# A change to a kernel

A Trainium2 kernel in raw Bass. Each change is traced through the code before it is run; then its result is given, and at the end why.

## The inputs

From the reference program:

~~~python
kernel_name = 'mk_prb_d4_jaxref_r8_6595e9'
~~~

The reference program's inputs, by name, type and shape:

~~~text
L0_attn_z: float32 [8, 256, 128]
L0_attn_wq: float32 [128, 64]
L0_attn_wk: float32 [128, 64]
L0_attn_wv: float32 [128, 64]
L0_attn_fcq_w: float32 [64, 1024]
L0_attn_fcq_b: float32 [1024]
L0_attn_fck_w: float32 [64, 1024]
L0_attn_fck_b: float32 [1024]
L0_attn_fcv_w: float32 [64, 1024]
L0_attn_fcv_b: float32 [1024]
L0_attn_fco_w: float32 [1024, 128]
L0_attn_fco_b: float32 [128]
L0_ffn_ln_g: float32 [128]
L0_ffn_ln_b: float32 [128]
L0_ffn_w_qkv_l: float32 [128, 1536]
L0_ffn_w_out_l: float32 [512, 128]
L0_ffn_null_q: float32 [128]
L0_ffn_rt_q: float32 [1, 128]
L0_ffn_rt_kv: float32 [1, 128]
L0_ffn_rms_g: float32 [128]
L0_ffn_w_q_h: float32 [128, 512]
L0_ffn_w_kv_h: float32 [128, 8, 128]
L0_ffn_null_kv: float32 [2, 8, 64]
L0_ffn_w_out_h: float32 [512, 128]
L1_attn_Wq: float32 [256, 128]
L1_attn_Wk: float32 [256, 128]
L1_attn_Wv: float32 [1024, 128]
L1_attn_Wk_enc: float32 [256, 128]
L1_attn_Wv_enc: float32 [1024, 128]
L1_attn_Wout: float32 [128, 1024]
L1_ffn_w_router: float32 [8, 128]
L1_ffn_w1: float32 [8, 128, 176]
L1_ffn_w2: float32 [8, 176, 128]
L1_ffn_w3: float32 [8, 128, 176]
L2_attn_w_qkv: float32 [384, 128]
L2_attn_w_proj: float32 [128, 128]
L2_attn_b_proj: float32 [128]
L2_ffn_Wr: float32 [128, 8]
L2_ffn_W1: float32 [8, 128, 512]
L2_ffn_W2: float32 [8, 512, 128]
L3_attn_W_in: float32 [512, 128]
L3_attn_conv_w: float32 [256, 1, 4]
L3_attn_conv_b: float32 [256]
L3_attn_W_x: float32 [33, 256]
L3_attn_A_log: float32 [256, 16]
L3_attn_D_param: float32 [256]
L3_attn_W_dt: float32 [256, 1]
L3_attn_b_dt: float32 [256]
L3_attn_W_out: float32 [128, 256]
L3_ffn_qweights: int32 [6, 128, 128]
L3_ffn_scales: float32 [6, 128, 8]
L3_ffn_biases: float32 [6, 128]
L3_ffn_lora_a: float32 [6, 32, 128]
L3_ffn_lora_b: float32 [6, 128, 32]
L3_ffn_ln_gamma: float32 [3, 128]
L3_ffn_ln_beta: float32 [3, 128]
~~~

## The kernel

This version passes the check below. Parts that the changes do not touch are left out, as marked.

~~~python
from contextlib import ExitStack, contextmanager
import numpy as np
import concourse.bass as bass
from concourse import mybir
F32 = mybir.dt.float32
I32 = mybir.dt.int32
BF16 = mybir.dt.bfloat16
ALU = mybir.AluOpType
ACT = mybir.ActivationFunctionType
AXX = mybir.AxisListType.X
BATCH, SEQ, DIM = 8, 256, 128
P = 128
TOKENS = BATCH * SEQ
TILES = TOKENS // P
SUB = SEQ // P
CHUNK = 512
CHUNKS = TOKENS // CHUNK
CT = CHUNK // P
LN_EPS = 1e-5
HEADS = 16
HD = 64
PAIRS = HEADS // 2
# ... lines 23 to 33 left out
QUADS = 4
# ... lines 35 to 37 left out
SLOTS = P * SLOT_TILES
SLOT_WIDTH = P + 2
# ... lines 40 to 44 left out
PART_ROWS = 32
# ... lines 46 to 62 left out
        self.engine, self.sem, self.n = engine, sem, 0
    def add(self, instruction):
        instruction.then_inc(self.sem, 1)
        self.n += 1
        return self.n
    def wait(self):
        self.engine.wait_ge(self.sem, self.n)
def keep_running(nc, k, into, times):
    for _ in range(times):
        nc.tensor.matmul(k.psum[into][:, :], k.ident[:, :], k.ident[:, :].unsqueeze(1).to_broadcast([P, CT, P]), start=True, stop=True)
def bank(k, i):
    return k.psum[i]
def layer_norm_stage(nc, k, loads=(), router=None):
    with signals(nc, "weights_loaded", "dve_step", "moments_ready", "rstd_ready", "tile_normed", "group_turned", "group_saved", "router_loaded", "logits_made", "logits_saved") as s:
# ... lines 77 to 139 left out
PAIR_BUF, PAIR_TBUF = 3, 2
# ... lines 141 to 150 stand in the diff
    for g in range(SEQS, GROUPS):
# ... lines 152 to 155 left out
def layer0_jobs(units):
# ... lines 157 to 166 stand in the diff
        if kind == "heavy":
            early[u - 2].append(("heavy_pairs", g, i))
# ... lines 169 to 176 stand in the diff
            late[first - 6].append(("keys", g, 0))
            late[first - 5].append(("values", g, 0))
            continue
        first_heavy = units.index((g, "heavy", 0))
        for i, job in enumerate((0, 2, 1, 3) if first_heavy > first else (1, 3, 0, 2)):
# ... lines 182 to 188 left out
def layer0_stage(nc, k, w, loads):
# ... lines 190 to 193 left out
    before, early, late = layer0_jobs(units)
# ... lines 195 to 209 stand in the diff
    def saved_count(job):
# ... lines 211 to 225 left out
    def out_place(u):
        g, kind, i = units[u]
# ... lines 228 to 230 left out
    def heads_in_turn(u):
# ... lines 232 to 239 stand in the diff
    def out_weights(g, p):
        return w.wo_folded[:, p, :] if not is_ffn(g) else w.wo_l[:, p, :]
    def value(g, h, kt):
        if not is_ffn(g):
# ... lines 244 to 253 stand in the diff
        def wait_made(engine, job):
            engine.wait_ge(s.job_made, number[job] + 1)
        with nc.Block() as block:
            @block.sync
            def _(sp):
                x = k.dram["x"]
# ... lines 260 to 270 stand in the diff
                    sp.dma_start(dst, src).then_inc(s.weights_loaded, 16)
# ... lines 272 to 277 stand in the diff
                sp.dma_start(w.scores_all[:, :, :].rearrange("p b n -> p (b n)"),
                             k.scratch.rearrange("b n -> (b n)").partition_broadcast(P)).then_inc(s.spread, 16)
# ... lines 280 to 288 stand in the diff
                        nc.gpsimd.tensor_scalar(weights[:, 0, :], weights[:, 0, :], HD ** -0.5, None, ALU.mult).then_inc(s.scaled, 1)
                def weigh_null():
                    pool.wait_ge(s.scaled, 1)
                    nc.gpsimd.tensor_tensor(w.null_product, w.qkv_h[:, 0, :], w.null_row, ALU.mult).then_inc(s.null_weighted, 1)
                def cast_mask():
                    nc.gpsimd.tensor_copy(k.window_rows[:, :], k.window_f32[:, 0:P]).then_inc(s.mask_cast, 1)
                    nc.gpsimd.tensor_copy(k.window_cols[:, :], k.window_f32[:, P:P + 2 * SEQ]).then_inc(s.mask_cast, 1)
                def add_bias(q):
                    pool.wait_ge(s.bias_summed, 1)
# ... lines 298 to 311 stand in the diff
                        wait_made(pool, ("gather", SEQS + q - 2, 0))
# ... lines 313 to 334 left out
                for u in range(SEQS * PAIRS + 1):
# ... lines 336 to 340 left out
                        scale_weights()
# ... lines 342 to 351 stand in the diff
                    choose(q)
            @block.tensor
            def _(pe):
                def do(job):
# ... lines 356 to 359 left out
                    elif OPENING[n] in OPENING[:n]:
                        wait_saved(pe, before[OPENING.index(OPENING[n])])
                    if what == "x_turn":
                        pe.wait_ge(s.x_normed, CT * (i + 1))
# ... lines 364 to 375 stand in the diff
                        for j in range(4):
# ... lines 377 to 395 stand in the diff
                    elif what == "bias":
                        pe.wait_ge(s.weights_loaded, 16 * len(more_loads))
# ... lines 398 to 401 left out
                    elif what == "logits":
# ... lines 403 to 414 stand in the diff
                            pe.wait_ge(s.scaled, 2)
                        src = w.xlT if is_ffn(g) else k.xnT
# ... lines 417 to 430 left out
                    elif what == "heavy_keys":
                        last = nc.tensor.matmul(jb[:, 0:SEQ], w.qkv_h[:, 1, P * (2 * i + 1):P * (2 * i + 2)], w.xrT[:, tokens(g)], start=True, stop=True)
# ... lines 433 to 443 stand in the diff
                    elif what == "null_scores":
                        if g == SEQS:
                            pe.wait_ge(s.null_weighted, 2)
                        wait_saved(pe, ("gather", g, 0))
# ... lines 448 to 464 left out
                def scores(u):
                    g, kind, i = units[u]
# ... lines 467 to 523 left out
                def add_to_output(u):
# ... lines 525 to 534 left out
                    for t in range(SUB):
                        cols = slice(P * t, P * (t + 1))
# ... lines 537 to 540 left out
                def scatter(g):
# ... lines 542 to 545 left out
                    for t in range(SUB):
                        cols = slice(P * t, P * (t + 1))
                        last = nc.tensor.matmul(k.psum[YB][:, cols], w.chosen_T[:, g % 3, cols], w.y_heavy[:, g % 2, :], start=(opens and t == 0),
                                                stop=(closes and t == SUB - 1))
# ... lines 550 to 557 stand in the diff
                    if u < U:
# ... lines 559 to 573 left out
            def _(act):
                def root(c):
                    tiles = slice(CT * c, CT * (c + 1))
                    act.wait_ge(s.variance_ready, c + 1)
                    nc.scalar.activation(k.rstd[:, tiles], k.rms[:, tiles], ACT.Sqrt).then_inc(s.rstd_ready, 1)
                def do(job):
# ... lines 580 to 586 left out
                    elif what == "query_turn":
# ... lines 588 to 598 stand in the diff
                        ins = nc.scalar.activation(k.values[:, g % 2, i // 2, CHUNK:2 * CHUNK], jb[:, :], ACT.Copy, scale=k.route_w[:, 2, n:n + 1])
# ... lines 600 to 630 left out
                def save_out(u):
                    act.wait_ge(s.values_weighed, u + 1)
                    nc.scalar.activation(k.outT[:, units[u][0] % 2, out_place(u), :], k.psum[OB][:, 0:SEQ], ACT.Copy).then_inc(s.out_saved, 1)
                def descend(i):
                    act.wait_ge(s.route_dve, i + 1)
                    nc.scalar.activation(k.route_exp[:, :], k.route_arg[:, :], ACT.Exp, accum_out=k.route_sum[:, :]).then_inc(s.act_step, 1)
# ... lines 637 to 646 stand in the diff
                for u in steps:
# ... lines 648 to 661 left out
            def _(dve):
                step = Steps(dve, s.dve_step)
                def chunk_statistics(c):
                    dve.wait_ge(x_loaded[c], 16)
                    tiles = range(CT * c, CT * (c + 1))
                    for t in tiles:
                        step.add(nc.vector.bn_stats(k.stats[:, t, :], k.x[:, t, :]))
                    step.wait()
                    for t in tiles:
                        step.add(nc.vector.bn_aggr(k.moments[:, t, :], k.stats[:, t, :]))
                    step.wait()
                    cols = slice(CT * c, CT * (c + 1))
                    step.add(nc.vector.tensor_scalar(k.rstd[:, cols], k.moments[:, cols, 1], LN_EPS, None, ALU.add))
                    step.wait()
                    nc.vector.reciprocal(k.rms[:, cols], k.rstd[:, cols]).then_inc(s.variance_ready, 1)
                def chunk_norm(c):
                    dve.wait_ge(s.rstd_ready, c + 1)
                    for t in range(CT * c, CT * (c + 1)):
                        nc.vector.tensor_scalar(k.xn[:, t, :], k.x[:, t, :], k.moments[:, t, 0:1], k.rstd[:, t:t + 1],
                                                ALU.subtract, ALU.mult).then_inc(s.x_normed, 1)
# ... lines 682 to 691 left out
                def add_output(g):
                    q = g % SEQS
                    tile, yb = q * SUB, k.psum[YB]
                    rows = k.x[:, tile:tile + SUB, :]
# ... lines 696 to 709 left out
                def do(job):
                    what, g, i = job
                    if by_act(job):
                        return
# ... lines 714 to 720 stand in the diff
                        for n, dst in enumerate((k.queryT[:, i, :], k.keysT[:, i, :])):
                            ins = nc.vector.tensor_copy(dst, jb[:, SEQ * n:SEQ * (n + 1)])
                    elif what == "keys":
                        ins = nc.vector.tensor_copy(k.yT[:, g % 2, :], jb[:, 0:SEQ])
# ... lines 725 to 750 stand in the diff
                        ins = nc.vector.tensor_copy(k.values[:, g % 2, i // 2, 0:CHUNK], jb[:, :])
                    elif what == "route_turn":
                        ins = nc.vector.tensor_copy(k.route_cols[:, :, :, :].rearrange("p a t r -> p (a t r)"), jb[:, 0:4 * 16])
                    elif what == "values":
                        made = jb[:, 0:SUB * P].rearrange("p (t n) -> p t n", t=SUB)
                        nc.vector.tensor_copy(k.values[:, g % 2, :, 0:HD], made[:, :, 0:HD])
                        ins = nc.vector.tensor_tensor(w.row_term[:, g % 2, :, :], made[:, :, HD:HD + HEADS], w.row_base[:, :].unsqueeze(1).to_broadcast([P, SUB, HEADS]), ALU.add)
                    else:
# ... lines 759 to 767 left out
                def negmax(u):
                    dve.wait_ge(s.scores_ready, u + 1)
                    for j in heads_in_turn(u):
                        src = k.psum[score_bank(u, j)][:, :].rearrange("p (t n) -> p t n", t=SUB)
# ... lines 772 to 823 left out
                    nc.vector.tensor_copy(k.outT[:, units[u][0] % 2, out_place(u), :], k.psum[OB][:, 0:SEQ]).then_inc(s.out_saved, 1)
# ... lines 825 to 838 stand in the diff
# ... lines 839 to 842 left out
                    if u in out_steps:
# ... lines 844 to 851 stand in the diff
                        dve.wait_ge(s.null_weighted, 1)
                        nc.vector.reduce_sum(w.null_w[:, :], w.null_product.rearrange("p (h e) -> p h e", e=HD), AXX).then_inc(s.null_weighted, 1)
# ... lines 854 to 1022 left out
    pre, early, late = [[[] for _ in range(QUADS * BATCH + 9)] for _ in range(3)]
    before = [("straight", 0, 0), ("swapped", 0, 0), ("straight", 0, 1), ("swapped", 0, 1)]
# ... lines 1025 to 1043 left out
    before, pre, early, late = narrow_jobs()
# ... lines 1045 to 1063 left out
        def wait_saved(engine, job):
            engine.wait_ge(s.job_saved, number[job] + 1)
        def wait_made(engine, job):
            engine.wait_ge(s.job_made, number[job] + 1)
# ... lines 1068 to 1176 left out
                            last = nc.tensor.matmul(ring_bank(("turned", g), j)[:, SEQ * kt:SEQ * (kt + 1)],
                                                    key_set(g)[rows_of(j), P * kt:P * (kt + 1)], k.shifted_query[rows_of(j), n // 2, :], start=True, stop=True)
# ... lines 1179 to 1311 left out
        jobs = [(0, 0, ("query_keys", q, 0)), (0, 1, ("enc_keys", q, 0)), (1, 0, ("values", q, 0)), (1, 1, ("values", q, 1)), (2, 0, ("values", q, 2)),
                (2, 1, ("values", q, 3)), (3, 0, ("enc_values", q, 0)), (3, 1, ("query_keys", q, 1))]
        for step, slot, job in jobs:
# ... lines 1315 to 1330 left out
    before, slots = taylor_jobs()
# ... lines 1332 to 1337 left out
        return job[0] in ("values", "enc_values", "y_turn")
# ... lines 1339 to 1346 left out
        def wait_saved(engine, job):
            engine.wait_ge(s.act_saved_job if by_act(job) else s.dve_saved_job, saved_count(job))
        def wait_made(engine, job):
            engine.wait_ge(s.job_made, number[job] + 1)
# ... lines 1351 to 1468 left out
                def do(job):
                    what, q, i = job
                    if not by_act(job):
                        return
                    wait_made(act, job)
                    jb = job_bank(job)
                    if what == "values":
                        if q >= 2 and i == 0:
                            act.wait_ge(s.weighed, 2 * QUADS * (q - 1))
                        t, half = i // 2, i % 2
                        ins = nc.scalar.activation(w.values1[:, q % 2, t, PAIRS * half:PAIRS * (half + 1), 0:HD], jb[:, :].rearrange("p (h d) -> p h d", d=HD),
                                                   ACT.Copy)
                    elif what == "enc_values":
                        nc.scalar.activation(w.v_enc[0:L1_ENC, q % 2, :, 0:HD], jb[0:L1_ENC, :].rearrange("p (o d) -> p o d", d=HD), ACT.Copy)
                        ins = nc.scalar.activation(w.v_enc[L1_ENC:P, q % 2, :, V1:V1 + HD], jb[L1_ENC:P, :].rearrange("p (o d) -> p o d", d=HD), ACT.Copy)
                    else:
                        if q >= 2 and i == 0:
                            wait_made(act, ("output", q - 2, 0))
                        ins = nc.scalar.activation(k.outT[:, q % 2, 2 * i:2 * i + 2, :].rearrange("p o n -> p (o n)"), jb[:, :], ACT.Copy)
                    ins.then_inc(s.act_saved_job, 1)
# ... lines 1489 to 1517 left out
                def do(job):
                    what, q, i = job
                    if by_act(job):
                        return
                    wait_made(dve, job)
                    jb = job_bank(job)
                    if what == "counts":
                        ins = nc.vector.tensor_copy(k.count_parts[:, :], jb[:, 0:2 * P])
                    elif what == "query_keys":
                        if q >= 2:
                            dve.wait_ge(s.scores_ready, QUADS * (q - 1))
                        for one in range(2):
                            nc.vector.tensor_scalar(w.query[:, q % 2, 2 * i + one, :], jb[:, 0:SEQ], k.head16[:, one:one + 1], None, ALU.mult)
                        ins = nc.vector.tensor_copy(w.kT[:, q % 2, i, :], jb[:, SEQ:2 * SEQ])
                    elif what == "enc_keys":
                        if q >= 2:
                            dve.wait_ge(s.scores_ready, QUADS * (q - 1))
                        ins = nc.vector.tensor_copy(w.k_encT[:, q % 2, :, :].rearrange("p c n -> p (c n)"), jb[:, 0:2 * L1_ENC])
                    else:
                        rows = k.x[:, SUB * q:SUB * (q + 1), :]
                        ins = nc.vector.tensor_tensor(rows, rows, jb[:, 0:SEQ].rearrange("p (t n) -> p t n", t=SUB), ALU.add)
                    ins.then_inc(s.dve_saved_job, 1)
# ... lines 1540 to 1584 left out
    for dst, name in w.expert_loads:
# ... lines 1586 to 2131 left out
                def root(i):
                    tiles = couple_tiles(i)
                    act.wait_ge(s.moments_ready, i + 1)
                    nc.scalar.activation(k.rstd[:, tiles], k.rstd[:, tiles], ACT.Sqrt).then_inc(s.rstd_ready, 1)
# ... lines 2136 to 2238 left out
def layer3(nc, k, d, out):
    with ExitStack() as held:
        def sb(name, shape, dt=F32):
            return held.enter_context(nc.sbuf_tensor(name, shape, dt))
# ... lines 2243 to 2251 left out
        loads = [(w.w_in[:, :], d["w_in3"]), (w.conv_w[:, :, :], d["conv_w"]), (w.conv_b[:, :], d["conv_b"]), (w.w_x[:, :, :], d["w_x"]),
# ... lines 2253 to 2266 left out
        with ExitStack() as ffn:
# ... lines 2268 to 2270 left out
            w.shift = ffn.enter_context(nc.sbuf_tensor("shift", [P, TILES], F32))
            quantised_ffn_stage(nc, k, w, out)
def layer0(nc, k, d):
    with ExitStack() as held:
# ... lines 2275 to 2301 stand in the diff
    w.silu = flat[:, 2 * CHUNK:2 * CHUNK + 2 * L1_H].rearrange("p (i n) -> p i n", i=2)
    w.row_T = flat[:, 3 * CHUNK:3 * CHUNK + 2 * P].rearrange("p (i n) -> p i n", i=2)
    w.flags = flat[:, 3 * CHUNK + 2 * P:3 * CHUNK + 2 * P + SLOT_TILES]
    values = k.values[:, :, :, :].rearrange("p i t n -> p (i t n)")
# ... lines 2306 to 2311 left out
        def sb(name, shape):
            return held.enter_context(nc.sbuf_tensor(name, shape, F32))
# ... lines 2314 to 2327 left out
        loads = [(dst, d[name]) for dst, name in (
            (w.w_q[:, :], "w_q1"), (w.w_k[:, :], "w_k1"), (w.w_k_enc[:, :], "w_k_enc1"), (w.w_v[:, :], "w_v1"), (w.w_v_enc[:, :], "w_v_enc1"),
            (w.w_out[:, :, :], "w_out1"), (w.causal[:, :], "causal"), (k.counting[:, :], "counting"), (k.routing[:, :], "routing"))]
        layer_norm_stage(nc, k, loads, router=(w.router[:, :], d["router1"]))
        taylor_attention_stage(nc, k, w)
        sparse_experts_stage(nc, k, w, True)
def layer2(nc, k, d):
    with ExitStack() as held:
        def sb(name, shape):
            return held.enter_context(nc.sbuf_tensor(name, shape, F32))
# ... lines 2338 to 2344 left out
        loads = [(w.w_rot[:, :, :], d["w_rot"]), (w.w_v[:, :], d["w_v2"]), (w.wo[:, :], d["wo2"]), (w.obias[:, :], d["obias2"].partition_broadcast(P)), (w.head_rows[:, :], d["head_rows"])]
        layer_norm_stage(nc, k, loads, router=(w.router[:, :], d["router2"]))
        narrow_attention_stage(nc, k, w)
        sparse_experts_stage(nc, k, w, False)
def build(nc, d, out):
    with ExitStack() as held:
        def sb(name, shape, dt=F32):
            return held.enter_context(nc.sbuf_tensor(name, shape, dt))
        k = Names(
            dram=d, slots_1=nc.dram_tensor("slots_1", (SLOTS, SLOT_WIDTH), F32, kind="Internal").ap(),
            slots_2=nc.dram_tensor("slots_2", (SLOTS, SLOT_WIDTH), F32, kind="Internal").ap(),
# ... lines 2356 to 2361 stand in the diff
            logits=sb("logits", [16, SEQ]), logit_max=sb("logit_max", [16, 1]), neg_a=sb("neg_a", [16, 1]), floor_m=sb("floor_m", [16, 1]),
# ... lines 2363 to 2419 left out
def lay_out(i):
    z = np.zeros
    f = np.float32
    a = {}
# ... lines 2424 to 2438 stand in the diff
    a["wv0"] = i["L0_attn_wv"]
# ... lines 2440 to 2447 left out
    for h in range(PAIRS):
        rows = slice(HD * (h % 2), HD * (h % 2 + 1))
# ... lines 2450 to 2462 left out
        for half in range(2):
# ... lines 2464 to 2474 left out
    scale = np.array([L2_D ** -0.5, 1.0])[None, :, None]
# ... lines 2476 to 2502 left out
    for turn, half, n, j, one in np.ndindex(2, 2, 2, 4, 2):
# ... lines 2504 to 2543 left out
~~~

## The check

Each version is built for the chip and then run in the instruction-level simulator with its race detector on. The run must end, and the outputs must be finite and agree with the reference within bounds. A version can fail by a data race, a semaphore race, a deadlock, NaN or inf, wrong values, a read of memory that it has not written, or a refusal by the build. The simulator fills memory that was never written with NaN and refuses most reads of bytes that still belong to an earlier tile.

## Change 1, to the kernel above

~~~diff
--- before.py
+++ after.py
@@ -141,10 +141,10 @@
 PBUF = 4
 SEQS = BATCH
 GROUPS = 2 * SEQS
-DESCENT_FROM = 6
+DESCENT_FROM = 8
 DESCENT_LAST = DESCENT_FROM + DESCENTS - 1
 ROUTE = Names(scores=DESCENT_LAST, weights=DESCENT_LAST + 1, turn=DESCENT_LAST + 2, columns=DESCENT_LAST + 2,
-              ranks={DESCENT_LAST + 3: (0, 1), DESCENT_LAST + 4: (2, 3)} | {DESCENT_LAST + 1 + n: (n,) for n in range(4, TILES)}, choice=DESCENT_LAST + 1 + TILES)
+              ranks={DESCENT_LAST + 3 + n: (SUB * n, SUB * n + 1) for n in range(SEQS)}, choice=DESCENT_LAST + 3 + SEQS)
 LIGHT_PAIRS, HEAVY_UNITS = PAIRS // 2, 2
 def layer0_units():
     units = [(g, "main", p) for g in range(SEQS) for p in range(PAIRS)]
@@ -157,10 +157,9 @@
     U = len(units)
     before, early, late = [], [[] for _ in range(U + 4)], [[] for _ in range(U + 4)]
     before += [("x_turn", 0, 0), ("query_turn", 0, 0), ("query_turn", 0, 1), ("keys", 0, 0), ("fused", 0, 0), ("biases", 0, 0), ("pair", 0, 0), ("pair", 0, 1),
-               ("values", 0, 0), ("fused", 0, 1)]
-    for step, jobs in enumerate(([("fold_turn", 0, 0)], [("fold", 0, 0), ("x_turn", 0, 1)], [("fold", 0, 1), ("x_turn", 0, 2)], [("bias", 0, 0), ("x_turn", 0, 3)],
-                                 [("logits", 0, 0)])):
-        late[step] += jobs
+               ("row_weights", 0, 0), ("values", 0, 0), ("fused", 0, 1)]
+    for step, job in enumerate((("biases", 0, 1), ("fold", 0, 0), ("fold", 0, 1), ("x_turn", 0, 1), ("x_turn", 0, 2), ("x_turn", 0, 3), ("logits", 0, 0), ("bias", 0, 0), ("scale_turn", 0, 0))):
+        late[step].append(job)
     for u, (g, kind, i) in enumerate(units):
         if u < 2:
             continue
@@ -169,8 +168,6 @@
             late[u - 2].append(("heavy_keys", g, i))
         else:
             early[u - 2].append(("pair", g, i))
-    for q in range(SEQS):
-        late[PAIRS + 4 * q].append(("norm_turn", q, 0))
     for g in range(1, GROUPS):
         first = [n for n, unit in enumerate(units) if unit[0] == g][0]
         if g < SEQS:
@@ -195,15 +192,15 @@
     steps = range(U + 4)
     order = before + [job for u in steps for job in early[u] + late[u]]
     number = {job: i for i, job in enumerate(order)}
-    first_loads, fold_loads, main_loads, more_loads = loads
-    OPENING = (7, 6, 5, 4, 2, 7, 6, 5, 4, 3)
+    first_loads, query_loads, fold_loads, main_loads, more_loads = loads
+    OPENING = (7, 6, 5, 4, 2, 7, 6, 5, 4, 2, 3)
     def job_bank(job):
         return k.psum[OPENING[number[job]] if number[job] < len(before) else JB]
     def is_ffn(g):
         return g >= SEQS
     def by_act(job):
         what, g, i = job
-        return what in ("x_turn", "fused", "norm_turn", "gather", "null_probs", "heavy_out") or (what, i) == ("query_turn", 0) \
+        return what in ("x_turn", "fused", "fold", "gather", "null_probs", "heavy_out") or (what, i) == ("query_turn", 0) \
             or (what == "values" and is_ffn(g) and i % 2 == 1)
     def is_main(u):
         return 0 <= u < U and units[u][1] == "main"
@@ -232,8 +229,11 @@
         return (1, 0) if u % 3 == 1 else (0, 1)
     def tokens(g):
         return slice(SEQ * (g % SEQS), SEQ * (g % SEQS + 1))
-    def x_turned(g):
-        return ("x_turn", 0, g // 2) if not is_ffn(g) else ("norm_turn", g - SEQS, 0)
+    def wait_turned(engine, g):
+        if is_ffn(g):
+            engine.wait_ge(s.rows_turned, 3 * (g - SEQS + 1))
+        else:
+            wait_saved(engine, ("x_turn", 0, g // 2))
     def weights_of(g, p):
         cols = slice(P * p, P * (p + 1))
         return (w.qkv_l[:, 0, cols], w.qkv_l[:, 1, cols]) if is_ffn(g) else (w.fused[:, p, :],)
@@ -244,10 +244,11 @@
             return k.values[:, g % 2, kt, 0:HD]
         return k.values[:, g % 2, kt, HD * h:HD * (h + 1)]
     with signals(nc, "x_loaded_0", "x_loaded_1", "x_loaded_2", "x_loaded_3", "first_loaded", "fold_loaded", "main_loaded", "weights_loaded", "variance_ready", "rstd_ready", "x_normed",
-                 "moments_ready", "scales_ready", "zeroed", "scaled", "value_fold_loaded", "mask_cast", "null_weighted", "bias_summed", "bias_added", "rows_normed", "shift_ready", "pool_normed",
+                 "moments_ready", "scales_ready", "zeroed", "scaled", "query_loaded", "scales_sent", "scales_spread_0", "scales_spread_1", "rows_turned", "weighted_rows", "row_weights_summed", "mask_cast", "null_weighted", "bias_summed", "bias_added", "shift_ready", "pool_normed",
                  "filled", "job_made", "act_saved_job", "dve_saved_job", "scores_ready", "negmax_ready", "key_max_ready", "probs_ready", "null_args",
                  "null_exps", "sums_ready", "recip_ready", "null_weights", "probs_normed", "turned", "turned_saved", "values_weighed", "out_saved",
                  "output_made", "output_added", "route_dve", "route_act", "act_step", "dve_step", "scored", "exped", "weighted", "sent", "spread", "columns_ready", "ranked", "chosen") as s:
+        scales_spread = (s.scales_spread_0, s.scales_spread_1)
         x_loaded = (s.x_loaded_0, s.x_loaded_1, s.x_loaded_2, s.x_loaded_3)
         def wait_saved(engine, job):
             engine.wait_ge(s.act_saved_job if by_act(job) else s.dve_saved_job, saved_count(job))
@@ -260,11 +261,12 @@
                 sp.dma_start(k.x[:, 0:CT, :], x[:, 0:CT, :]).then_inc(s.x_loaded_0, 16)
                 for dst, src in first_loads:
                     sp.dma_start(dst, src).then_inc(s.first_loaded, 16)
+                for dst, src in query_loads:
+                    sp.dma_start(dst, src).then_inc(s.query_loaded, 16)
                 for dst, src in fold_loads:
                     sp.dma_start(dst, src).then_inc(s.fold_loaded, 16)
                 for c in range(1, CHUNKS):
                     sp.dma_start(k.x[:, CT * c:CT * (c + 1), :], x[:, CT * c:CT * (c + 1), :]).then_inc(x_loaded[c], 16)
-                sp.dma_start(w.fc[:, 1, :], k.dram["fc"][:, 1, :]).then_inc(s.value_fold_loaded, 16)
                 for dst, src in main_loads:
                     sp.dma_start(dst, src).then_inc(s.main_loaded, 16)
                 for dst, src in more_loads:
@@ -272,6 +274,13 @@
                 sp.wait_ge(s.weights_loaded, 16 * len(more_loads))
                 for slots in (k.slots_1, k.slots_2):
                     sp.dma_start(slots, k.dram["slot_fill"]).then_inc(s.filled, 16)
+                wait_saved(sp, ("scale_turn", 0, 0))
+                sp.dma_start(k.scales, w.scale_turned[:, :]).then_inc(s.scales_sent, 16)
+                sp.wait_ge(s.scales_sent, 16)
+                for q in range(SEQS):
+                    if q >= 2:
+                        sp.wait_ge(s.rows_turned, 3 * (q - 1))
+                    sp.dma_start(w.scale_rows[:, q % 2, :, :], k.scales.rearrange("(a t) p -> a (t p)", a=2)[:, SEQ * q:SEQ * (q + 1)].partition_broadcast(P)).then_inc(scales_spread[q % 2], 16)
                 sp.wait_ge(s.scored, 1)
                 sp.dma_start(k.scratch, k.logits[0:BATCH, :]).then_inc(s.sent, 16)
                 sp.wait_ge(s.sent, 16)
@@ -280,9 +289,16 @@
                 sp.wait_ge(s.filled, 32)
             @block.gpsimd
             def _(pool):
-                nc.gpsimd.memset(w.wv_turned[:, :, :], 0.0).then_inc(s.zeroed, 1)
                 nc.gpsimd.memset(w.null_out[:, :], 0.0).then_inc(s.zeroed, 1)
                 nc.gpsimd.memset(k.null_probsT[:, :], 0.0).then_inc(s.zeroed, 1)
+                pool.wait_ge(s.query_loaded, 16 * len(query_loads))
+                pool.wait_ge(s.fold_loaded, 16 * len(fold_loads))
+                nc.gpsimd.tensor_tensor(w.row_product, w.fc[:, :], w.kbias_rows, ALU.mult).then_inc(s.weighted_rows, 1)
+                for c in range(1, CHUNKS):
+                    pool.wait_ge(s.rstd_ready, c + 1)
+                    for t in range(CT * c, CT * (c + 1)):
+                        nc.gpsimd.tensor_scalar(k.xn[:, t, :], k.x[:, t, :], k.moments[:, t, 0:1], k.rstd[:, t:t + 1], ALU.subtract, ALU.mult)\
+                            .then_inc(s.x_normed, 1)
                 def scale_weights():
                     pool.wait_ge(s.weights_loaded, 16 * len(more_loads))
                     for weights in (w.qkv_h, w.qkv_l):
@@ -298,14 +314,18 @@
                     pool.wait_ge(s.x_normed, TILES)
                     rows = k.x[:, SUB * q:SUB * (q + 1), :]
                     nc.gpsimd.tensor_tensor(rows, rows, w.obias[:, :].unsqueeze(1).to_broadcast([P, SUB, P]), ALU.add).then_inc(s.bias_added, 1)
-                def norm_row(q, i):
-                    pool.wait_ge(s.scales_ready, 1)
-                    if q >= 2:
-                        wait_made(pool, ("norm_turn", q - 2, 0))
-                    half, t = i // SUB, i % SUB
-                    n = SUB * q + t
-                    nc.gpsimd.tensor_scalar(w.norm_rows[q % 2][:, SUB * half + t, :], k.xn[:, n, :], w.norm_scale[:, half, n:n + 1], None, ALU.mult)\
-                        .then_inc(s.rows_normed, 1)
+                def scale_turned(q, i):
+                    src, rows = k.xnT[:, tokens(q)], w.scale_rows[:, q % 2, :, :]
+                    if i == 0:
+                        wait_saved(pool, ("x_turn", 0, q // 2))
+                        pool.wait_ge(scales_spread[q % 2], 16 * (q // 2 + 1))
+                        pool.wait_ge(s.weights_loaded, 16 * len(more_loads))
+                        nc.gpsimd.scalar_tensor_tensor(w.xlT[:, tokens(q)], src, w.cols[:, 0:1], rows[:, 0, :], ALU.mult, ALU.mult).then_inc(s.rows_turned, 1)
+                    elif i == 1:
+                        nc.gpsimd.scalar_tensor_tensor(w.xrT[:, tokens(q)], src, w.cols[:, 2:3], rows[:, 1, :], ALU.mult, ALU.mult).then_inc(s.rows_turned, 1)
+                    else:
+                        pool.wait_ge(s.rows_turned, 3 * q + 2)
+                        nc.gpsimd.tensor_scalar(w.xlT[:, tokens(q)], w.xlT[:, tokens(q)], w.cols[:, 1:2], None, ALU.add).then_inc(s.rows_turned, 1)
                 def choose(q):
                     pool.wait_ge(s.ranked, q + 1)
                     if q >= 2:
@@ -342,10 +362,10 @@
                     if u == 4:
                         weigh_null()
                         cast_mask()
-                    if 0 <= u - 4 < 4 * SEQS:
-                        norm_row((u - 4) // 4, (u - 4) % 4)
                     if 0 <= u - 9 < SEQS:
                         add_bias(u - 9)
+                    if 18 <= u < 18 + 5 * SEQS and (u - 18) % 5 < 3:
+                        scale_turned((u - 18) // 5, (u - 18) % 5)
                     if u in (60, 62):
                         choose((u - 60) // 2)
                 for q in range(2, SEQS):
@@ -364,12 +384,13 @@
                         for j in range(CT):
                             last = nc.tensor.transpose(jb[:, P * j:P * (j + 1)], k.xn[:, CT * i + j, :], k.ident[:, :])
                     elif what == "query_turn":
-                        pe.wait_ge(s.fold_loaded, 16 * len(fold_loads))
+                        pe.wait_ge(s.query_loaded, 16 * len(query_loads))
                         for j in range(4):
                             p = 4 * i + j
-                            last = nc.tensor.matmul(jb[:, P * j:P * (j + 1)], w.fc[:, 0, P * p:P * (p + 1)], w.inT[:, 0, :], start=True, stop=True)
+                            last = nc.tensor.matmul(jb[:, P * j:P * (j + 1)], w.fc[0:HD, P * p:P * (p + 1)], w.inT[0:HD, 0, :], start=True, stop=True)
                     elif what == "keys":
-                        wait_saved(pe, x_turned(g))
+                        wait_turned(pe, g)
+                        pe.wait_ge(s.fold_loaded, 16 * len(fold_loads))
                         last = nc.tensor.matmul(jb[:, 0:SEQ], w.wk[:, :], k.xnT[:, tokens(g)], start=True, stop=True)
                     elif what == "fused":
                         wait_saved(pe, ("query_turn", 0, i))
@@ -377,19 +398,14 @@
                             p = 4 * i + j
                             last = nc.tensor.matmul(jb[:, P * j:P * (j + 1)], w.query_turned[:, p, :], w.key_fold[:, p, :], start=True, stop=True)
                     elif what == "biases":
+                        for j in range(4):
+                            p = 4 * i + j
+                            last = nc.tensor.matmul(jb[:, j:j + 1], w.key_fold[:, p, :], w.qbias[:, p:p + 1], start=True, stop=True)
+                    elif what == "row_weights":
+                        pe.wait_ge(s.row_weights_summed, 1)
                         for n in range(2):
-                            wait_saved(pe, ("query_turn", 0, n))
-                        for p in range(PAIRS):
-                            heads = slice(2 * p, 2 * p + 2)
-                            nc.tensor.matmul(jb[:, heads], w.query_turned[:, p, :], w.kbias[:, heads], start=True, stop=True)
-                            nc.tensor.matmul(jb[:, HEADS + 2 * p:HEADS + 2 * p + 2], w.qbias[:, p:p + 1].to_broadcast([P, P]), w.kbias[:, heads], start=True, stop=True)
-                            last = nc.tensor.matmul(jb[:, 2 * HEADS + p:2 * HEADS + p + 1], w.key_fold[:, p, :], w.qbias[:, p:p + 1], start=True, stop=True)
-                    elif what == "fold_turn":
-                        pe.wait_ge(s.value_fold_loaded, 16)
-                        for o in range(PAIRS):
-                            last = nc.tensor.transpose(jb[:, HD * o:HD * (o + 1)], w.fc[:, 1, P * o:P * (o + 1)], k.ident[0:HD, 0:HD])
+                            last = nc.tensor.matmul(jb[:, HEADS * n:HEADS * (n + 1)], w.inT[:, n, :], w.row_sums[:, :], start=True, stop=True)
                     elif what == "fold":
-                        wait_saved(pe, ("fold_turn", 0, 0))
                         pe.wait_ge(s.main_loaded, 16 * len(main_loads))
                         for o in range(4 * i, 4 * (i + 1)):
                             last = nc.tensor.matmul(jb[:, P * (o % 4):P * (o % 4 + 1)], w.wv_turned[:, o, :], w.wo[:, o, :], start=True, stop=True)
@@ -403,12 +419,11 @@
                         for b in range(BATCH):
                             last = nc.tensor.matmul(jb[0:16, 0:SEQ], w.route_tokens[:, b, :], k.xnT[:, SEQ * b:SEQ * (b + 1)],
                                                     start=(b == 0), stop=(b == BATCH - 1))
-                    elif what == "norm_turn":
-                        pe.wait_ge(s.rows_normed, 2 * SUB * (g + 1))
-                        for j in range(2 * SUB):
-                            last = nc.tensor.transpose(jb[:, P * j:P * (j + 1)], w.norm_rows[g % 2][:, j, :], k.ident[:, :])
+                    elif what == "scale_turn":
+                        pe.wait_ge(s.scales_ready, 1)
+                        last = nc.tensor.transpose(jb[0:2 * TILES, 0:P], w.norm_scale[:, :, :].rearrange("p a t -> p (a t)"), k.ident[:, :])
                     elif what == "pair":
-                        wait_saved(pe, x_turned(g))
+                        wait_turned(pe, g)
                         if not is_ffn(g):
                             wait_saved(pe, ("fused", 0, i // 4))
                         else:
@@ -433,11 +448,11 @@
                     elif what == "values" and is_ffn(g):
                         t, half = i // 2, i % 2
                         first = tokens(g).start + P * t
-                        wait_saved(pe, x_turned(g))
+                        wait_turned(pe, g)
                         last = nc.tensor.matmul(jb[:, :], (w.xlT, w.xrT)[half][:, first:first + P], (w.qkv_l, w.qkv_h)[half][:, 2, :], start=True, stop=True)
                     elif what == "values":
-                        wait_saved(pe, x_turned(g))
-                        wait_saved(pe, ("biases", 0, 0))
+                        wait_turned(pe, g)
+                        wait_saved(pe, ("row_weights", 0, 0))
                         for t in range(SUB):
                             first = tokens(g).start + P * t
                             last = nc.tensor.matmul(jb[:, P * t:P * t + HD + HEADS], k.xnT[:, first:first + P], w.wv[:, :], start=True, stop=True)
@@ -550,8 +565,8 @@
                     if closes:
                         last.then_inc(s.output_made, 1)
                 pe.wait_ge(s.first_loaded, 16 * len(first_loads))
-                keep_running(nc, k, 0, 4)
-                pe.wait_ge(s.zeroed, 3)
+                keep_running(nc, k, 0, 2)
+                pe.wait_ge(s.zeroed, 2)
                 for job in before:
                     do(job)
                 for u in steps:
@@ -588,11 +603,8 @@
                         ins = nc.scalar.activation(w.query_turned[:, 4 * i:4 * (i + 1), :].rearrange("p o n -> p (o n)"), jb[:, :], ACT.Copy)
                     elif what == "fused":
                         ins = nc.scalar.activation(w.fused[:, 4 * i:4 * (i + 1), :].rearrange("p o n -> p (o n)"), jb[:, :], ACT.Copy, scale=HD ** -0.5)
-                    elif what == "norm_turn":
-                        if g == 0:
-                            act.wait_ge(s.weights_loaded, 16 * len(more_loads))
-                        nc.scalar.activation(w.xlT[:, SEQ * g:SEQ * (g + 1)], jb[:, 0:SEQ], ACT.Identity, scale=w.cols[:, 0:1], bias=w.cols[:, 1:2])
-                        ins = nc.scalar.activation(w.xrT[:, SEQ * g:SEQ * (g + 1)], jb[:, SEQ:2 * SEQ], ACT.Copy, scale=w.cols[:, 2:3])
+                    elif what == "fold":
+                        ins = nc.scalar.activation(w.wo_folded[:, 4 * i:4 * (i + 1), :].rearrange("p o e -> p (o e)"), jb[:, :], ACT.Copy)
                     elif what == "values":
                         n = SUB * (g - SEQS) + i // 2
                         act.wait_ge(s.columns_ready, 1)
@@ -637,10 +649,13 @@
                     act.wait_ge(s.act_step, i + 1)
                     nc.scalar.activation(k.route_log[:, :], k.route_sum[:, :], ACT.Ln).then_inc(s.route_act, 1)
                 root(0)
-                for job in before:
-                    do(job)
-                for c in range(1, CHUNKS):
-                    root(c)
+                do(("x_turn", 0, 0))
+                do(("query_turn", 0, 0))
+                root(1)
+                do(("fused", 0, 0))
+                root(2)
+                do(("fused", 0, 1))
+                root(3)
                 act.wait_ge(s.moments_ready, 2)
                 nc.scalar.activation(w.norm_scale[:, :, :], w.norm_scale[:, :, :], ACT.Sqrt).then_inc(s.scales_ready, 1)
                 nc.scalar.preload_act_table_set("natural_log_exp_and_others")
@@ -714,7 +729,7 @@
                     wait_made(dve, job)
                     jb = job_bank(job)
                     if what == "pair" and not is_ffn(g):
-                        if g == 0 and i == 0:
+                        if g == 0 and i % 4 == 0:
                             step.wait()
                         ins = nc.vector.tensor_scalar(k.queryT[:, i, :], jb[:, 0:SEQ], w.fused_bias[:, i:i + 1], None, ALU.add)
                     elif what == "pair":
@@ -725,26 +740,22 @@
                     elif what == "query_turn":
                         ins = nc.vector.tensor_copy(w.query_turned[:, 4 * i:4 * (i + 1), :].rearrange("p o n -> p (o n)"), jb[:, :])
                     elif what == "biases":
-                        step.add(nc.vector.tensor_scalar(w.fused_bias[:, :], jb[:, 2 * HEADS:2 * HEADS + PAIRS], HD ** -0.5, None, ALU.mult))
-                        step.add(nc.vector.tensor_scalar(w.row_base[:, :], jb[:, HEADS:2 * HEADS], HD ** -0.5, None, ALU.mult))
-                        ins = nc.vector.tensor_scalar(w.wv[:, HD:HD + HEADS], jb[:, 0:HEADS], HD ** -0.5, None, ALU.mult)
+                        ins = nc.vector.tensor_scalar(w.fused_bias[:, 4 * i:4 * (i + 1)], jb[:, 0:4], HD ** -0.5, None, ALU.mult)
+                    elif what == "row_weights":
+                        nc.vector.tensor_scalar(w.wv[:, HD:HD + HEADS], jb[:, 0:HEADS], HD ** -0.5, None, ALU.mult)
+                        ins = nc.vector.tensor_scalar(w.row_base[:, :], jb[:, HEADS:2 * HEADS], HD ** -0.5, None, ALU.mult)
                     elif what == "heavy_pairs":
                         p = LIGHT_PAIRS + 2 * i
                         nc.vector.tensor_copy(k.queryT[:, p:p + 2, 0:P], jb[:, 0:2 * P].rearrange("p (a n) -> p a n", a=2))
                         ins = nc.vector.tensor_copy(k.keysT[:, p, :], jb[:, SEQ:2 * SEQ])
                     elif what == "heavy_keys":
                         ins = nc.vector.tensor_copy(k.keysT[:, LIGHT_PAIRS + 2 * i + 1, :], jb[:, 0:SEQ])
-                    elif what == "fold_turn":
+                    elif what == "bias":
                         dve.wait_ge(s.zeroed, 1)
-                        turned = jb[:, :].rearrange("p (o e) -> p o e", e=HD)
-                        nc.vector.tensor_copy(w.wv_turned[0:HD, :, 0:HD], turned[0:HD, :, :])
-                        ins = nc.vector.tensor_copy(w.wv_turned[HD:P, :, HD:P], turned[HD:P, :, :])
-                    elif what == "fold":
-                        ins = nc.vector.tensor_copy(w.wo_folded[:, 4 * i:4 * (i + 1), :].rearrange("p o e -> p (o e)"), jb[:, :])
-                    elif what == "bias":
-                        dve.wait_ge(s.zeroed, 2)
                         nc.vector.tensor_tensor(w.obias[:, :], w.obias[:, :], jb[:, 0:P], ALU.add).then_inc(s.bias_summed, 1)
                         ins = nc.vector.tensor_copy(w.null_out[0:8, :], jb[0:8, P:2 * P])
+                    elif what == "scale_turn":
+                        ins = nc.vector.tensor_copy(w.scale_turned[:, :], jb[0:2 * TILES, 0:P])
                     elif what == "logits":
                         ins = nc.vector.tensor_copy(k.logits[:, :], jb[0:16, 0:SEQ])
                     elif what == "values" and is_ffn(g):
@@ -825,14 +836,15 @@
                 chunk_statistics(0)
                 chunk_norm(0)
                 chunk_statistics(1)
-                for job in before[:4]:
+                do(("query_turn", 0, 1))
+                do(("keys", 0, 0))
+                dve.wait_ge(s.weighted_rows, 1)
+                nc.vector.reduce_sum(w.row_sums[:, :], w.row_product.rearrange("p (h e) -> p h e", e=HD), AXX).then_inc(s.row_weights_summed, 1)
+                chunk_statistics(2)
+                for job in before[5:10]:
                     do(job)
-                chunk_statistics(2)
-                do(before[5])
                 chunk_statistics(3)
                 second_scales()
-                for job in before[6:]:
-                    do(job)
                 for u in steps:
                     if is_main(u - O_AFTER):
                         save_out(u - O_AFTER)
@@ -844,8 +856,6 @@
                         add_output(out_steps[u])
                     if 1 <= u <= U:
                         normalise(u - 1)
-                    if u in (0, 1, 2):
-                        chunk_norm(u + 1)
                     for job in late[u]:
                         do(job)
                     if u == 7:
@@ -2275,27 +2285,30 @@
         def sb(name, shape):
             return held.enter_context(nc.sbuf_tensor(name, shape, F32))
         w = Names(
-            cols=sb("norm_cols", [P, 3]), inT=sb("in_T", [HD, 1, P]), fc=sb("fc", [HD, 2, HEADS * HD]), fused=sb("fused", [P, PAIRS, P]),
-            query_turned=sb("query_turned", [P, PAIRS, P]), key_fold=sb("key_fold", [P, PAIRS, P]), wk=sb("wk", [P, P]), qbias=sb("qbias", [P, PAIRS]), kbias=sb("kbias", [P, HEADS]),
+            cols=sb("norm_cols", [P, 3]), inT=sb("in_T", [HD + 1, 2, P]), fc=sb("fc", [HD + 1, HEADS * HD]), row_sums=sb("row_sums", [HD + 1, HEADS]), scale_turned=sb("scale_turned", [2 * TILES, P]), scale_rows=sb("scale_rows", [P, 2, 2, SEQ]), fused=sb("fused", [P, PAIRS, P]),
+            query_turned=sb("query_turned", [P, PAIRS, P]), key_fold=sb("key_fold", [P, PAIRS, P]), wk=sb("wk", [P, P]), qbias=sb("qbias", [P, PAIRS]),
             fused_bias=sb("fused_bias", [P, PAIRS]), row_base=sb("row_base", [P, HEADS]), row_term=sb("row_term", [P, 2, SUB, HEADS]), vbias=sb("vbias", [P, PAIRS]), obias=sb("obias", [P, P]), wv=sb("wv", [P, HD + HEADS]),
             wv_turned=k.keys[:, 12:16, :].rearrange("p a (o n) -> p (a o) n", n=P), wo_folded=sb("wo_folded", [P, PAIRS, P]),
             null_row=k.keys[:, 8:10, :].rearrange("p a n -> p (a n)"), null_product=k.keys[:, 10:12, :].rearrange("p a n -> p (a n)"), norm_scale=sb("norm_scale", [P, 2, TILES]),
-            norm_rows=[k.values[:, i, 0, CHUNK:2 * CHUNK].rearrange("p (t n) -> p t n", n=P) for i in range(2)], null_w=sb("null_w", [P, PAIRS]), wo=sb("wo", [P, PAIRS, P]), qkv_l=sb("qkv_l", [P, 3, 512]), qkv_h=sb("qkv_h", [P, 3, 512]), wo_l=sb("wo_l", [P, 4, P]),
+            null_w=sb("null_w", [P, PAIRS]), wo=sb("wo", [P, PAIRS, P]), qkv_l=sb("qkv_l", [P, 3, 512]), qkv_h=sb("qkv_h", [P, 3, 512]), wo_l=sb("wo_l", [P, 4, P]),
             wo_h=sb("wo_h", [P, 4, P]), null_v=sb("null_v", [P, 4, 8]), null_q=sb("null_q", [P, P]),
             route_tokens=sb("route_tokens", [P, BATCH, 16]), xlT=sb("xlT", [P, TOKENS]), xrT=sb("xrT", [P, TOKENS]),
             slot_row=sb("slot_row", [P, P]), chosen_in=sb("chosen_in", [P, 2, SUB, P]), chosen_out=sb("chosen_out", [P, 2, SUB, P]), chosen_T=sb("chosen_T", [P, 3, SEQ]),
             xgT=sb("xgT", [P, 2, P]), y_heavy=sb("y_heavy", [P, 2, P]), null_out=sb("null_out", [P, P]), earlier=k.gate_cmp[:, 0:4, :, :].rearrange("p j t e -> p (j t e)").rearrange("p (t n) -> p t n", t=SUB), compare=k.masked_scores[:, :, :, :].rearrange("p i t n -> p (i t) n"),
             scores_all=k.keys[:, PAIRS:HEADS, :])
+        w.row_product = w.wo_folded[0:HD + 1, :, :].rearrange("p o n -> p (o n)")
+        w.kbias_rows = w.xlT[0:HD + 1, 0:HEADS * HD]
         first_loads = [(k.ident[:, :], d["ident"])]
-        fold_loads = [(w.inT[:, :, :], d["inT"]), (w.fc[:, 0, :], d["fc"][:, 0, :]), (w.key_fold[:, :, :], d["key_fold"]), (w.wk[:, :], d["wk0"]),
-                      (w.qbias[:, :], d["qbias"]), (w.kbias[:, :], d["kbias"]), (w.wv[:, 0:HD], d["wv0"])]
-        main_loads = [(w.wo[:, :, :], d["wo0"])]
+        query_loads = [(w.inT[:, :, :], d["inT"]), (w.fc[:, :], d["fc"])]
+        fold_loads = [(w.wk[:, :], d["wk0"]), (w.key_fold[:, :, :], d["key_fold"]), (w.qbias[:, :], d["qbias"]),
+                      (w.kbias_rows, d["kbias"].partition_broadcast(HD + 1)), (w.wv[:, 0:HD], d["wv0"])]
+        main_loads = [(w.wo[:, :, :], d["wo0"]), (w.wv_turned[:, :, :], d["wv_turned"])]
         more_loads = [(w.vbias[:, :], d["vbias"]), (w.obias[:, :], d["obias0"].partition_broadcast(P)), (w.wo_h[:, :, :], d["wo_h"]), (w.null_v[:, :, :], d["null_v"]),
                       (w.cols[:, :], d["cols"]), (w.route_tokens[:, :, :], d["route_tokens"]), (k.logk[:, :], d["logk"]), (w.qkv_h[:, :, :], d["qkv_h"]),
                       (w.null_row, d["null_k"].partition_broadcast(P)), (w.qkv_l[:, :, :], d["qkv_l"]), (w.wo_l[:, :, :], d["wo_l"]),
                       (w.null_q[:, :], d["null_q"].partition_broadcast(P)), (k.window_f32, d["window"]), (w.earlier[:, :, :], d["earlier"]), (w.slot_row[:, :], d["slot_row"]),
                       (k.head16[:, :], d["head16"]), (k.rot_cos[:, :, :], d["rot_cos"]), (k.rot_sin[:, :, :], d["rot_sin"])]
-        layer0_stage(nc, k, w, (first_loads, fold_loads, main_loads, more_loads))
+        layer0_stage(nc, k, w, (first_loads, query_loads, fold_loads, main_loads, more_loads))
 def use_experts_buffers(k, w, width):
     flat = k.queryT[:, :, :].rearrange("p h n -> p (h n)")
     w.hid = flat[:, 0:2 * width].rearrange("p (i n) -> p i n", i=2)
@@ -2356,6 +2369,7 @@
             found_1=nc.dram_tensor("found_1", (2 * TOKENS + SLOTS, P), F32, kind="Internal").ap(),
             found_2=nc.dram_tensor("found_2", (2 * TOKENS + SLOTS, P), F32, kind="Internal").ap(),
             c_rows=nc.dram_tensor("c_rows", (L3_N, TOKENS), F32, kind="Internal").ap(), scratch=nc.dram_tensor("scratch", (BATCH, SEQ), F32, kind="Internal").ap(),
+            scales=nc.dram_tensor("scales", (2 * TILES, P), F32, kind="Internal").ap(),
             psum_all=held.enter_context(nc.psum_tensor("psum_all", [P, 8 * CHUNK], F32)),
             x=sb("x", [P, TILES, P]), xn=sb("xn", [P, TILES, P]), xnT=sb("xnT", [P, TOKENS]), ident=sb("ident", [P, P]),
             stats=sb("stats", [P, TILES, 6]), moments=sb("moments", [P, TILES, 2]), rstd=sb("rstd", [P, TILES]), rms=sb("rms", [P, TILES]),
@@ -2424,15 +2438,16 @@
     a["x"] = i["L0_attn_z"]
     a["ident"] = np.eye(P, dtype=f)
     a["cols"] = np.stack([i["L0_ffn_ln_g"], i["L0_ffn_ln_b"], i["L0_ffn_rms_g"]], 1)
-    a["inT"] = i["L0_attn_wq"].T[:, None, :]
-    a["fc"] = np.stack([i[f"L0_attn_{n}"] for n in ("fcq_w", "fcv_w")], 1)
+    a["inT"] = np.zeros((HD + 1, 2, P), f)
+    a["inT"][0:HD, 0], a["inT"][HD, 1] = i["L0_attn_wq"].T, 1.0
+    a["fc"] = np.concatenate([i["L0_attn_fcq_w"], i["L0_attn_fcq_b"][None, :]], 0)
+    a["kbias"] = i["L0_attn_fck_b"]
     a["wk0"] = np.concatenate([i["L0_attn_wk"]] * 2, 1)
-    a["key_fold"] = np.zeros((P, PAIRS, P), f)
-    a["kbias"] = np.zeros((P, HEADS), f)
+    a["key_fold"], a["wv_turned"] = np.zeros((P, PAIRS, P), f), np.zeros((P, PAIRS, P), f)
     for h in range(HEADS):
         half = slice(HD * (h % 2), HD * (h % 2 + 1))
         a["key_fold"][half, h // 2, half] = i["L0_attn_fck_w"][:, HD * h:HD * (h + 1)].T
-        a["kbias"][half, h] = i["L0_attn_fck_b"][HD * h:HD * (h + 1)]
+        a["wv_turned"][half, h // 2, half] = i["L0_attn_fcv_w"][:, HD * h:HD * (h + 1)].T
     a["qbias"] = i["L0_attn_fcq_b"].reshape(PAIRS, P).T
     a["vbias"] = i["L0_attn_fcv_b"].reshape(PAIRS, P).T
     a["obias0"] = i["L0_attn_fco_b"]
~~~

### Trace

1. The diff in order.
- Constants: DESCENT_FROM goes 6 to 8, and the rank steps become eight steps of two tiles.
- Jobs: "row_weights" is added, "biases" is split in two, and "fold_turn" and "norm_turn" go. Late steps 0 to 8 get one job each. OPENING has 11 banks. by_act swaps "norm_turn" for "fold".
- wait_turned uses rows_turned. New semaphores: query_loaded, scales_sent, scales_spread_0/1, rows_turned, weighted_rows, row_weights_summed.
- SP: query_loads, and a scales round trip through DRAM into scale_rows.
- Pool: row_product, normalisation of chunks 1 to 3, and scale_turned into xlT and xrT.
- PE: fc[0:HD], "biases" for four pairs, "row_weights", "scale_turn", and zeroed at 2.
- ACT: "fold", with the roots interleaved among opening jobs.
- DVE: step.wait() at `i % 4 == 0`, rewritten "biases", "row_weights", a reduce_sum, and a new opening order.
- Buffers and host: row_product lies in wo_folded, kbias_rows lies in xlT, wv_turned is loaded from the host, and inT/fc get 65 rows.

2. Numbers of the row weights. row_product is [65, 1024], and wo_folded's free size is 8*128 = 1024. row_sums is [65, 16]. With inT[64,0] = 0, half n = 0 gives wq times the per-head sums. With only inT[64,1] = 1, half n = 1 gives the bias products on all 128 partitions. These equal the old `jb[:, 0:HEADS]` and `jb[:, HEADS:2 * HEADS]`. Both operands start at partition 0, and the values agree.

3. Does row_product, lying in wo_folded, get overwritten early? The reduce signals row_weights_summed. PE waits for it in "row_weights" before it issues the "fold" jobs, and ACT writes wo_folded only after fold is made. Likewise kbias_rows in xlT is read by the pool before weighted_rows, which the reduce awaits. The pool's first xlT write waits for later x_turn saves and weight loads. Both reuses hold.

4. Does x_normed now have unordered increments? DVE gives 4 in chunk_norm(0). The pool begins only at `pool.wait_ge(s.rstd_ready, c + 1)` with c = 1, value 2. That comes from root(1), which needs variance_ready 2, issued on DVE after chunk_norm(0). DVE is a strict FIFO, so its four increments precede by this chain. The value 4 is therefore DVE's, while 8, 12 and 16 are the pool's.

5. zeroed: null_out is now the first memset, and `dve.wait_ge(s.zeroed, 1)` guards the null_out write. PE waits for 2, matching two memsets. wv_turned arrives in main_loads, which "fold" awaits.

6. Opening order. PE numbers and banks: x_turn 0 (7), query_turn 1 (6) and 2 (5), keys 3 (4), fused 4 (2), biases 5 (7), pairs 6 (6) and 7 (5), row_weights 8 (4), values 9 (2), fused 10 (3). ACT saves 0, 1, 4, 10. DVE saves 2, 3, then `before[5:10]`, which is 5 to 9. Each engine follows the PE order. root(2) needs chunk_statistics(2), which needs no later ACT result, so no cycle shows here.

7. fused_bias, first trip. The old "biases" code used `step.add(nc.vector.tensor_scalar(w.fused_bias...` and the first pair called step.wait(), so the increment of dve_step covered the write. The new line is `ins = nc.vector.tensor_scalar(w.fused_bias[:, 4 * i:4 * (i + 1)], ...)`, with no step.add. DVE jobs signal dve_saved_job, the semaphore wait_saved uses for them. step.wait() waits for dve_step at step.n, whose last printed increment before the pair is in chunk_statistics(2). That value was already reached and awaited there. Thus step.wait() at pair (0,0) waits for nothing of "biases".

8. Could another wait order it? The pair instruction is `tensor_scalar(k.queryT[:, i, :], jb[:, 0:SEQ], w.fused_bias[:, i:i + 1], ...)`. It runs on DVE directly after biases (0,0), behind wait_made(dve, pair).
- PE before pair (0,0) waits for x_turn saved (ACT), fused (0,0) saved (ACT), and bank 6's earlier user query_turn (0,0), saved by ACT.
- Pair (0,1) reuses bank 5 and waits for query_turn (0,1), DVE's first save, which precedes biases.
- Bank 7 is awaited before biases, not after it.

So job_made for the pair can arrive with the bias write still in flight.

9. Does DVE program order suffice? The Trainium skill's VectorE page states that the drain does not make a same-engine read-after-write safe, and that a [P,1] statistic used as the next op's per-partition scalar is read stale without a semaphore. This is that pattern: fused_bias[:, 0:1] is read by the very next DVE instruction. The access is unordered. The tail of `do` (759 to 767) is left out; the printed lines carry no step on this instruction.

10. Comparison with the neighbours. "row_weights" writes row_base, and "values" on DVE reads it, but PE's values job has `wait_saved(pe, ("row_weights", 0, 0))`, so that one is ordered. Pair (0,4) comes at early step 2, after biases (0,1) at late step 0. Both use JB, whose reuse wait lies in the left-out lines 356 to 359.

11. scale_turned: the xlT write at i = 0 and its reread at i = 2 are separated by `pool.wait_ge(s.rows_turned, 3 * q + 2)`. scale_rows has two slots, and SP's wait for 3*(q-1) covers slot q-2. Each parity has its own semaphore, and the pool awaits 16*(q//2+1). PE's `3 * (g - SEQS + 1)` matches three increments per group.

12. SP now sends scores only after scale_rows for q = 7 is issued, which needs rows_turned 18, made by the pool near u = 45. Whether a rank step falls earlier depends on DESCENTS, which is left out; a stall cannot be shown.

13. Space: fc drops 4096 bytes, scale_rows adds 4096, and inT and scale_turned add 512 each. Growth is about 1 KiB, and the total cannot be formed.

14. Weighing: the decisive fault is the DVE write of fused_bias by biases (0,0), read by pair (0,0) with a step.wait() that no longer covers it. It lies in the opening, on every schedule, ahead of any possible stall in routing. The forecast is a data race on fused_bias.

Verdict before the run: it fails with a data race (chance of passing: 12 in 100).

### Result

The version was refused by the build.

~~~text
ValueError: I-336: Engine Pool is invalid for TensorScalarPtr instruction. Must be DVE. A scalar_tensor_tensor runs only on the Vector engine (DVE), and the compiler refuses the program. Use nc.vector.scalar_tensor_tensor
  line 2311, in layer0: layer0_stage(nc, k, w, (first_loads, query_loads, fold_loads, main_loads, more_loads))
  line 290, in layer0_stage: @block.gpsimd
  line 368, in _: scale_turned((u - 18) // 5, (u - 18) % 5)
  line 323, in scale_turned: nc.gpsimd.scalar_tensor_tensor(w.xlT[:, tokens(q)], src, w.cols[:, 0:1], rows[:, 0, :], ALU.mult, ALU.mult).then_inc(s.rows_turned, 1)
~~~

## Trying a fix

The build refuses `nc.gpsimd.scalar_tensor_tensor` in `scale_turned`: I-336 says that this instruction runs only on DVE. The change added two such calls, for `w.xlT` at i = 0 (named at line 323) and for `w.xrT` at i = 1. Pool needs the same arithmetic from forms it already runs: `tensor_tensor` for the row factor, then `tensor_scalar` with `w.cols`. The xlT scale joins its bias add, while xrT needs one more instruction. A group then makes four increments of `rows_turned`, so every factor 3 becomes 4. Keeping the work on Pool keeps the change's plan; moving it would alter DVE's order. Separately, steps 7 to 9 show `fused_bias` read with no wait on its write; waiting for the saved "biases" job supplies that order.

~~~diff
--- before.py
+++ after.py
@@ -232,5 +232,5 @@
     def wait_turned(engine, g):
         if is_ffn(g):
-            engine.wait_ge(s.rows_turned, 3 * (g - SEQS + 1))
+            engine.wait_ge(s.rows_turned, 4 * (g - SEQS + 1))
         else:
             wait_saved(engine, ("x_turn", 0, g // 2))
@@ -280,5 +280,5 @@
                 for q in range(SEQS):
                     if q >= 2:
-                        sp.wait_ge(s.rows_turned, 3 * (q - 1))
+                        sp.wait_ge(s.rows_turned, 4 * (q - 1))
                     sp.dma_start(w.scale_rows[:, q % 2, :, :], k.scales.rearrange("(a t) p -> a (t p)", a=2)[:, SEQ * q:SEQ * (q + 1)].partition_broadcast(P)).then_inc(scales_spread[q % 2], 16)
                 sp.wait_ge(s.scored, 1)
@@ -321,10 +321,11 @@
                         pool.wait_ge(scales_spread[q % 2], 16 * (q // 2 + 1))
                         pool.wait_ge(s.weights_loaded, 16 * len(more_loads))
-                        nc.gpsimd.scalar_tensor_tensor(w.xlT[:, tokens(q)], src, w.cols[:, 0:1], rows[:, 0, :], ALU.mult, ALU.mult).then_inc(s.rows_turned, 1)
+                        nc.gpsimd.tensor_tensor(w.xlT[:, tokens(q)], src, rows[:, 0, :], ALU.mult).then_inc(s.rows_turned, 1)
                     elif i == 1:
-                        nc.gpsimd.scalar_tensor_tensor(w.xrT[:, tokens(q)], src, w.cols[:, 2:3], rows[:, 1, :], ALU.mult, ALU.mult).then_inc(s.rows_turned, 1)
+                        nc.gpsimd.tensor_tensor(w.xrT[:, tokens(q)], src, rows[:, 1, :], ALU.mult).then_inc(s.rows_turned, 1)
                     else:
-                        pool.wait_ge(s.rows_turned, 3 * q + 2)
-                        nc.gpsimd.tensor_scalar(w.xlT[:, tokens(q)], w.xlT[:, tokens(q)], w.cols[:, 1:2], None, ALU.add).then_inc(s.rows_turned, 1)
+                        pool.wait_ge(s.rows_turned, 4 * q + 2)
+                        nc.gpsimd.tensor_scalar(w.xlT[:, tokens(q)], w.xlT[:, tokens(q)], w.cols[:, 0:1], w.cols[:, 1:2], ALU.mult, ALU.add).then_inc(s.rows_turned, 1)
+                        nc.gpsimd.tensor_scalar(w.xrT[:, tokens(q)], w.xrT[:, tokens(q)], w.cols[:, 2:3], None, ALU.mult).then_inc(s.rows_turned, 1)
                 def choose(q):
                     pool.wait_ge(s.ranked, q + 1)
@@ -731,5 +732,5 @@
                     if what == "pair" and not is_ffn(g):
                         if g == 0 and i % 4 == 0:
-                            step.wait()
+                            wait_saved(dve, ("biases", 0, i // 4))
                         ins = nc.vector.tensor_scalar(k.queryT[:, i, :], jb[:, 0:SEQ], w.fused_bias[:, i:i + 1], None, ALU.add)
                     elif what == "pair":
~~~

Both refused calls become forms that the Pool block already uses, and the products are the same up to rounding. The wait for 4 * q + 2 covers both first writes, and the readers wait for all four. The bias wait names an earlier DVE job, so it cannot close a cycle. The remaining risks are the space total, the left-out routing steps behind SP's longer queue, and another race that the refusal hid; together they weigh noticeably. Chance of passing: 66 in 100.

The patched version was refused by the build.

~~~text
ValueError: Tensor name 'scales' already used (TensorDebugInfo(tensor_name='scales', format='NC', shape=VecI64([32, 128])))
  line 2557, in kernel: build(nc, d, out.rearrange("b (s p) n -> p (b s) n", p=P))
  line 2428, in build: layer3(nc, k, d, out)
  line 2258, in layer3: codes=sb("codes", [P, L3_LIN, P], I32), scales=sb("scales", [P, L3_LIN * P // L3_GROUP]), linear=sb("linear", [P, L3_LIN, P]),
  line 2253, in sb: return held.enter_context(nc.sbuf_tensor(name, shape, dt))
~~~

### A second try, on top of the first

The first try's fault is gone: the build passes layer0 and reaches layer3, where a second refusal that it hid shows. The change added `scales=nc.dram_tensor("scales", (2 * TILES, P), F32, kind="Internal").ap()` in `build`, of shape [32, 128], which is the shape in the message. Later `layer3` calls `sb("scales", ...)` at line 2258, through `nc.sbuf_tensor` at line 2253, and the name is already taken. The DRAM tensor is made before any layer, so the two names meet although the memories differ. The repair has to give one tensor another name. The DRAM one is what the change introduced, and only its string must differ: `k.scales` is a Python attribute, so the SP lines that use it stay as they are.

~~~diff
--- before.py
+++ after.py
@@ -2371,5 +2371,5 @@
             found_2=nc.dram_tensor("found_2", (2 * TOKENS + SLOTS, P), F32, kind="Internal").ap(),
             c_rows=nc.dram_tensor("c_rows", (L3_N, TOKENS), F32, kind="Internal").ap(), scratch=nc.dram_tensor("scratch", (BATCH, SEQ), F32, kind="Internal").ap(),
-            scales=nc.dram_tensor("scales", (2 * TILES, P), F32, kind="Internal").ap(),
+            scales=nc.dram_tensor("norm_scale_scratch", (2 * TILES, P), F32, kind="Internal").ap(),
             psum_all=held.enter_context(nc.psum_tensor("psum_all", [P, 8 * CHUNK], F32)),
             x=sb("x", [P, TILES, P]), xn=sb("xn", [P, TILES, P]), xnT=sb("xnT", [P, TOKENS]), ident=sb("ident", [P, P]),
~~~

The new string appears at no other printed place, and no address, count or order depends on it. Layer 0 was already traced through the build, so its tensors were accepted there, which speaks for the space total. What the refusals have hidden so far is the simulator run: the bias wait, the four increments per group, SP's longer queue ahead of the routing scores, and the reused buffers are still untested. Chance of passing: 72 in 100.

The patched version passed the check.

The run confirms the build, the counts of four and the renamed DRAM tensor in the simulator; the patched version was not run on a chip. The two refusals are cured, not quieted. What is given up is the fused form: Pool issues four instructions per group instead of three. The wait on the saved "biases" job was not tested alone, so the race on `fused_bias` stays unproven. That wait also rests on left-out lines: the body of `saved_count` (211 to 225) and the tail of DVE's `do` (759 to 767).

## Why change 1 failed

Two build rules decide the case, and both come from the messages: a `scalar_tensor_tensor` runs only on the Vector engine, and a new tensor is refused when its name is already in use, here an SBUF tensor after a DRAM one.

Before the change, `norm_row` scaled rows with Pool's `tensor_scalar`, PE turned them, and ACT applied `w.cols` by `activation`. None of these is the refused op. The scales stayed in SBUF as `norm_scale`, so there was no DRAM tensor to share a name with layer 3.

The trace in hindsight. Step 11 visited `scale_turned` and checked only slots, semaphore counts and the wait before the reread. It never asked whether `nc.gpsimd.scalar_tensor_tensor` is accepted on Pool. The printed sign was a new op on a new engine: the other printed compute calls on `nc.gpsimd` are `memset`, `tensor_copy`, `tensor_tensor` and `tensor_scalar`.

Step 3 gives a wrong reason for a right result: at q = 0 the wait before the first `xlT` write names x_turn (0,0), the first job that ACT saves, not a later one. Of the waits in `scale_turned` ahead of that write, `scales_spread` is the one that orders it after the product: it follows the saved "scale_turn", a DVE job after its wait for `weighted_rows`.

No step compared the new tensor names with those of the other layers. The line in `layer3` that already used the name "scales" is left out, so the printed code alone could not show that clash.

Step 14 ranked a run-time fault first, though a build refusal precedes any run. The race of steps 7 to 9 on `fused_bias` was not run, because the failing version was never built, and the patched version waits for that write. The stall left open in step 12 and the space left open in step 13 did not stop the patched version.

To carry over. When a change moves work to another engine with an op not otherwise issued there, check first that this engine accepts that op, before tracing its waits. Here a fused `scalar_tensor_tensor` on Pool is refused, while `tensor_tensor` followed by a waited `tensor_scalar` builds. A new tensor that lives for the whole kernel also needs a name that no layer uses.
